# A change to a kernel

A Trainium2 kernel in raw Bass. Each change is traced through the code before it is run; then its result is given, and at the end why.

## The inputs

From the reference program:

~~~python
kernel_name = 'mk_seq_preln_d2_jaxref_r8_4f5690'
~~~

The reference program's inputs, by name, type and shape:

~~~text
L0_attn_x: float32 [4, 512, 256]
L0_attn_Wq: float32 [256, 256]
L0_attn_bq: float32 [256]
L0_attn_Wk: float32 [256, 256]
L0_attn_bk: float32 [256]
L0_attn_Wv: float32 [256, 256]
L0_attn_bv: float32 [256]
L0_attn_Wo: float32 [256, 256]
L0_attn_bo: float32 [256]
L0_ffn_router_w: float32 [256, 64]
L0_ffn_router_bias: float32 [64]
L0_ffn_wg: float32 [64, 256, 64]
L0_ffn_wu: float32 [64, 256, 64]
L0_ffn_wd: float32 [64, 64, 256]
L0_ffn_swg: float32 [2, 256, 256]
L0_ffn_swu: float32 [2, 256, 256]
L0_ffn_swd: float32 [2, 256, 256]
L1_attn_gamma: float32 [256]
L1_attn_beta: float32 [256]
L1_attn_W1: float32 [128, 256]
L1_attn_b1: float32 [128]
L1_attn_W2: float32 [64, 128]
L1_attn_b2: float32 [64]
L1_attn_W3: float32 [1, 64]
L1_attn_b3: float32 [1]
L1_attn_Wqkv: float32 [192, 256]
L1_attn_bqkv: float32 [192]
L1_attn_Wout: float32 [256, 64]
L1_attn_bout: float32 [256]
L1_ffn_weight: float32 [256, 256]
L1_ffn_scale_weight: float32 [256]
L1_ffn_bias: float32 [256]
~~~

## The kernel

This version passes the check below. Parts that the changes do not touch are left out, as marked.

~~~python
from contextlib import ExitStack
import concourse.bass as bass
from concourse import mybir
F32 = mybir.dt.float32
BF16 = mybir.dt.bfloat16
ALU = mybir.AluOpType
ACT = mybir.ActivationFunctionType
AX = mybir.AxisListType
P = 128
B, S, D = 4, 512, 256
N = B * S
TB = S // P
TILES = N // P
C = D // P
# ... lines 15 to 19 left out
HEADS1, HD1, KW = 32, 2, 64
G = HEADS1 // 4
KEEP = int(S * 0.1)
GONE = -3.0e38
OFF = float(2.0 ** 126)
# ... lines 25 to 32 left out
def pause(eng, k):
    eng.sem_inc(k.passed, 1)
# ... lines 35 to 38 left out
def everyone(ap):
    return ap.partition_broadcast(P)
class Kernel:
    def __init__(self, nc, ctx, ins, out):
        self.nc, self.ctx, self.i, self.out = nc, ctx, ins, out
    def sem(self, name):
        return self.ctx.enter_context(self.nc.semaphore(name))
# ... lines 46 to 50 left out
        def _(sp):
            for t in range(4):
                sp.dma_start(k.x[:, 4 * t:4 * t + 4, :],
                             k.i["L0_attn_x"].rearrange("b (t p) d -> b p t d", p=P)[t]).then_inc(x_in, 16)
            sp.wait_ge(x_in, 64)
        @block.gpsimd
        def _(pool):
            pool.memset(k.ident[:, :], 0.0).then_inc(ident_step, 1)
            pool.memset(k.identb[:, :], 0.0).then_inc(ident_step, 1)
            pool.wait_ge(ident_step, 2)
            for m in (k.ident, k.identb):
                pool.affine_select(out=m[:, :], in_=m[:, :], compare_op=ALU.not_equal, fill=1.0, base=0,
                                   pattern=[[-1, P]], channel_multiplier=1).then_inc(ident_step, 1)
            pool.wait_ge(ident_step, 4)
def row_statistics(k, tag, src):
    nc = k.nc
    tile_done, step, root = k.sem(tag + "_tile_done"), k.sem(tag + "_step"), k.sem(tag + "_root")
    with ExitStack() as local:
        def sb(name, shape, dt=F32):
            return local.enter_context(nc.sbuf_tensor(tag + name, shape, dt))
        stats = sb("stats", [P, TILES, 6])
        half, spread, var, std, r0, r1 = (sb(n, [P, TILES]) for n in ("half", "spread", "var", "std", "r0", "r1"))
        block = local.enter_context(nc.Block())
# ... lines 74 to 103 left out
        def _(act):
            act.wait_ge(step, 7)
            act.activation(std[:, :], var[:, :], ACT.Sqrt).then_inc(root, 1)
# ... lines 107 to 114 left out
def first_attention(k):
    nc = k.nc
    i = k.i
    UNITS = HEADS0 * TB
    loaded = k.sem("a0_loaded")
    normed, turned, xt_ready = k.sem("a0_normed"), k.sem("a0_turned"), k.sem("a0_xt_ready")
    qk_done, qk_ready, v_done, v_ready = (k.sem("a0_" + n) for n in ("qk_done", "qk_ready", "v_done", "v_ready"))
    scored, peak, exped, inverse, weighted, wt_done, wt_ready = (
        k.sem("a0_" + n) for n in ("scored", "peak", "exped", "inverse", "weighted", "wt_done", "wt_ready"))
    mixed, mixed_ready, out_done, out_step = (k.sem("a0_" + n) for n in ("mixed", "mixed_ready", "out_done", "out_step"))
    with ExitStack() as local:
        def sb(name, shape, dt=F32):
            return local.enter_context(nc.sbuf_tensor("a0" + name, shape, dt))
# ... lines 128 to 134 left out
        negpeak, total, inv = (sb(n, [P, UNITS]) for n in ("negpeak", "total", "inv"))
# ... lines 136 to 138 left out
        tmp = sb("tmp", [P, 2, S])
        bank = local.enter_context(nc.psum_tensor("a0bank", [P, 8, 512], F32))
        xflat = k.x[:, :, :].rearrange("p t d -> p (t d)")
        block = local.enter_context(nc.Block())
        @block.sync
        def _(sp):
            sp.dma_start(wq[:, :, :], chunked(i["L0_attn_Wq"])).then_inc(loaded, 16)
            sp.dma_start(wk[:, :, :], chunked(i["L0_attn_Wk"])).then_inc(loaded, 16)
            sp.dma_start(wv[:, :, :], chunked(i["L0_attn_Wv"])).then_inc(loaded, 16)
            sp.dma_start(wo[:, :, :], i["L0_attn_Wo"].rearrange("(c p) n -> p c n", p=P)).then_inc(loaded, 16)
            for m in range(2):
                sp.dma_start(bq[:, m:m + 1], column(i["L0_attn_bq"][m * P:(m + 1) * P])).then_inc(loaded, 16)
                sp.dma_start(bk[:, m:m + 1], column(i["L0_attn_bk"][m * P:(m + 1) * P])).then_inc(loaded, 16)
            sp.dma_start(bv[:, :], everyone(i["L0_attn_bv"])).then_inc(loaded, 16)
            sp.dma_start(bo[:, :], everyone(i["L0_attn_bo"])).then_inc(loaded, 16)
# ... lines 154 to 160 left out
        def _(ve):
            ve.wait_ge(loaded, LOADED)
            with ve.Fori(0, B) as b:
# ... lines 164 to 185 left out
                for h in range(2):
                    at = b * (TB * D) + h * S
# ... lines 188 to 203 left out
        def _(act):
            act.wait_ge(loaded, LOADED)
            with act.Fori(0, B) as b:
# ... lines 207 to 214 left out
                for u in range(UNITS):
# ... lines 216 to 218 left out
                    act.activation(w[:, u % 2, :], bank[:, 2 + u % 2, :], ACT.Exp, bias=negpeak[:, u:u + 1],
                                   scale=0.5, accum_out=total[:, u:u + 1]).then_inc(exped, 1)
# ... lines 221 to 284 left out
def router(k):
    nc, i = k.nc, k.i
    loaded, set_up = k.sem("r_loaded"), k.sem("r_set_up")
    normed, turned, xt_ready = k.sem("r_normed"), k.sem("r_turned"), k.sem("r_xt_ready")
    logit_done, logit_ready, logit_turned = k.sem("r_logit_done"), k.sem("r_logit_ready"), k.sem("r_logit_turned")
    step, exped, comb_turned, comb_ready, stored = (k.sem("r_" + n) for n in (
        "step", "exped", "comb_turned", "comb_ready", "stored"))
    PAD = EXPERTS + 8
    with ExitStack() as local:
        def sb(name, shape, dt=F32):
            return local.enter_context(nc.sbuf_tensor("r" + name, shape, dt))
# ... lines 296 to 301 left out
        negpeak, total, inv = sb("negpeak", [P, TB]), sb("total", [P, TB]), sb("inv", [P, TB])
# ... lines 303 to 306 left out
        bank = local.enter_context(nc.psum_tensor("rbank", [P, 8, 512], F32))
        block = local.enter_context(nc.Block())
# ... lines 309 to 322 left out
        def _(pool):
            pool.memset(cap[:, 0:TOPK], -GONE).then_inc(set_up, 1)
            pool.memset(cap[:, TOPK:8], GONE).then_inc(set_up, 1)
            pool.memset(ones[:, :], 1.0).then_inc(set_up, 1)
# ... lines 327 to 412 left out
def experts(k):
    nc, i = k.nc, k.i
    H = N // 2
    R = 4
# ... lines 417 to 421 left out
    with ExitStack() as local:
        def sb(name, shape, dt=F32):
            return local.enter_context(nc.sbuf_tensor("e" + name, shape, dt))
# ... lines 425 to 434 left out
        block = local.enter_context(nc.Block())
# ... lines 436 to 442 left out
        def fetch(sp, tile, r, use, half, shared=None):
# ... lines 444 to 463 left out
        def _(sp):
            with sp.Fori(0, 2) as half:
                with sp.Fori(0, EXPERTS // 2 // R) as m:
                    for r in range(R):
                        fetch(sp, m * R + r, r, half * (2 * HT) + m * (2 * R) + 2 * r + 2, half)
                for r in range(R):
                    t = EXPERTS // 2 + r
                    fetch(sp, t, r, half * (2 * HT) + 2 * t + 2, half, shared=r)
# ... lines 472 to 507 left out
        def _(act):
            with act.Fori(0, 2 * HT) as t:
                for q in range(2):
                    act.wait_ge(hidden_done, t * 4 + 2 * q + 1)
                    act.wait_ge(scaled, t * 2 + q + 1)
                    act.activation(sg[:, q, :], gu[:, 2 * q, :], ACT.Silu).then_inc(gated, 1)
        @block.vector
        def _(ve):
            ve.sem_inc(scaled, 2)
            with ve.Fori(0, 2) as half:
# ... lines 518 to 533 left out
                for z in range(4):
                    at = half * (N // 2 // P * D) + z * 512
# ... lines 536 to 541 left out
def turn_weights_once(k):
    nc, i = k.nc, k.i
    loaded, scaled, turned, ready = (k.sem("w_" + n) for n in ("loaded", "scaled", "turned", "ready"))
    with ExitStack() as local:
        def sb(name, shape, dt=F32):
            return local.enter_context(nc.sbuf_tensor("w" + name, shape, dt))
# ... lines 548 to 550 left out
        wfs, scale = sb("wfs", [P, C, D]), sb("scale", [P, C])
        bank = local.enter_context(nc.psum_tensor("wbank", [P, 8, 512], F32))
        block = local.enter_context(nc.Block())
        wqkv = i["L1_attn_Wqkv"]
        @block.sync
        def _(sp):
            sp.dma_start(w1[:, :], i["L1_attn_W1"]).then_inc(loaded, 16)
            sp.dma_start(w2[:, :], i["L1_attn_W2"]).then_inc(loaded, 16)
            sp.dma_start(wqk[:, :], wqkv[0:P, :]).then_inc(loaded, 16)
            sp.dma_start(wv[:, :], wqkv[P:P + KW, :]).then_inc(loaded, 16)
            sp.dma_start(wout[:, :, :], i["L1_attn_Wout"].rearrange("(o p) n -> p o n", p=P)).then_inc(loaded, 16)
            sp.dma_start(wf[:, :, :], i["L1_ffn_weight"].rearrange("(o p) n -> p o n", p=P)).then_inc(loaded, 16)
            for o in range(2):
                sp.dma_start(scale[:, o:o + 1],
                             column(i["L1_ffn_scale_weight"][o * P:(o + 1) * P])).then_inc(loaded, 16)
        @block.vector
        def _(ve):
            ve.wait_ge(loaded, 128)
            for o in range(2):
                ve.tensor_scalar(wfs[:, o, :], wf[:, o, :], scale[:, o:o + 1], None, ALU.mult).then_inc(scaled, 1)
# ... lines 571 to 582 left out
        def _(pe):
            pe.wait_ge(loaded, 128)
            pe.wait_ge(scaled, 2)
            for dst, src, rows in turns():
                mm = pe.transpose(dst, src, k.ident[0:rows, 0:rows])
            mm.then_inc(turned, 1)
        @block.scalar
        def _(act):
# ... lines 591 to 593 left out
            for z in range(2):
                for c in range(C):
                    for d in range(HD1):
                        at = z * KW
# ... lines 598 to 606 left out
def keep_normalised(k):
    nc = k.nc
    normed, added = k.sem("y_normed"), k.sem("y_added")
    with nc.Block() as block:
        @block.vector
        def _(ve):
            xf, yf = (a[:, :, :].rearrange("p t d -> p (t d)") for a in (k.x, k.y))
            with ve.Fori(0, TILES) as t:
                at = bass.ds(t * D, D)
                ve.tensor_scalar(yf[:, at], xf[:, at], k.mean[:, bass.ds(t, 1)], k.rstd[:, bass.ds(t, 1)],
                                 ALU.subtract, ALU.mult).then_inc(normed, 1)
            with ve.Fori(0, TILES // 2) as t:
                at = bass.ds(t * 2 * D, 2 * D)
# ... lines 620 to 622 left out
def second_projections(k):
    nc, i = k.nc, k.i
    loaded, filled, wiped = k.sem("p_loaded"), k.sem("p_filled"), k.sem("p_wiped")
    normed, turned, xt_ready = k.sem("p_normed"), k.sem("p_turned"), k.sem("p_xt_ready")
# ... lines 627 to 629 left out
    with ExitStack() as local:
        def sb(name, shape, dt=F32):
            return local.enter_context(nc.sbuf_tensor("p" + name, shape, dt))
# ... lines 633 to 639 left out
        bank = local.enter_context(nc.psum_tensor("pbank", [P, 8, 512], F32))
        block = local.enter_context(nc.Block())
        scratch = (k.q_dram, k.k_dram)
        @block.sync
        def _(sp):
# ... lines 645 to 647 left out
            for z in range(2):
                byhead = i["L1_attn_bqkv"][z * KW:(z + 1) * KW].rearrange("(g c d a) -> c d g a", g=G, c=4, a=1)
                for c in range(4):
                    for d in range(HD1):
                        at = (c * HD1 + d) * G
# ... lines 653 to 659 left out
            with sp.Fori(0, B) as b:
                for z in range(2):
                    sp.wait_ge(parted, b * 8 + 4 * z + 4)
                    pause(sp, k)
                    for c in range(4):
                        at = 32 * c + ROW0
# ... lines 666 to 671 left out
        def _(pool):
            pool.memset(fill[:, 0, :], 0.0).then_inc(filled, 1)
            pool.memset(fill[:, 1, :], 1.0).then_inc(filled, 1)
# ... lines 675 to 703 left out
        def _(act):
            act.wait_ge(loaded, 16 * 20)
            with act.Fori(0, B) as b:
                for c in range(C):
                    act.wait_ge(turned, b * C + c + 1)
                    act.activation(xt[:, c, :], bank[:, c, :], ACT.Identity, bias=beta[:, c:c + 1],
                                   scale=gamma[:, c:c + 1]).then_inc(xt_ready, 1)
# ... lines 711 to 715 left out
        def _(pe):
            with pe.Fori(0, B) as b:
                pe.wait_ge(normed, b * TB + TB)
                for c in range(C):
                    for j in range(TB):
                        mm = transpose_features(pe, k, bank[:, c, :], rows, j, c)
                    mm.then_inc(turned, 1)
# ... lines 723 to 726 left out
                for z in range(2):
                    for c in range(C):
                        mm = pe.matmul(bank[0:KW, 4 + z, :], k.wqkvt[:, c, z * KW:(z + 1) * KW], xt[:, c, :],
                                       start=c == 0, stop=c == C - 1)
                    mm.then_inc(qk_done, 1)
                for j in range(TB):
                    for c in range(C):
                        mm = pe.matmul(bank[:, 3, j * KW:(j + 1) * KW], xt[:, c, j * P:(j + 1) * P],
                                       k.wqkvt[:, c, 2 * KW:3 * KW], start=c == 0, stop=c == C - 1)
# ... lines 736 to 739 left out
STEP_I = 8
STEPS = P // STEP_I
def pairwise(k):
    nc, i = k.nc, k.i
    ROUNDS = -(-KEEP // 8)
    assert ROUNDS == STEPS // 2 - 1
    R = 4
    PER = 3 * ROUNDS + 2
    AHEAD1 = 2 * R
    AHEAD2 = 2
    AHEAD3 = R
# ... lines 751 to 756 stand in the diff
        w3, b2, b3 = sb("w3", [P, 1]), sb("b2", [P, 1]), sb("b3", [P, 1])
        bands = sb("bands", [P, STEPS * 34])
        top = sb("top", [P, 2])
        window = sb("window", [P, R, 32])
        shift = sb("shift", [P, R, 4, 2])
        unit1 = sb("unit1", [P, R, STEP_I, S])
        unit2 = sb("unit2", [P, 2, 4, S])
        offdiag = sb("offdiag", [P, TB, S])
# ... lines 765 to 770 stand in the diff
        plus = k.hplus[:, :].rearrange("p (n c x) -> p n c x", c=4, x=32)
        maskf = k.mask[:, :, :].rearrange("p t s -> p (t s)")
        capf = cap[:, :, :].rearrange("p r e -> p (r e)")
        offf = offdiag[:, :, :].rearrange("p t s -> p (t s)")
        @block.sync
        def _(sp):
            for z in range(2):
                sp.dma_start(w3[z * KW:(z + 1) * KW, :], i["L1_attn_W3"].rearrange("o (g a) -> (o g) a", a=1)).then_inc(loaded, 16)
                sp.dma_start(b2[z * KW:(z + 1) * KW, :], column(i["L1_attn_b2"])).then_inc(loaded, 16)
            sp.dma_start(b3[:, :], everyone(i["L1_attn_b3"])).then_inc(loaded, 16)
        @block.gpsimd
        def _(pool):
# ... lines 783 to 785 left out
            pool.memset(cap[:, :, :], -GONE).then_inc(made, 1)
            pool.memset(sim[:, :], 0.0).then_inc(set_up, 1)
            pool.wait_ge(made, 4)
            pool.memset(cap[:, ROUNDS - 1, KEEP - 8 * (ROUNDS - 1):8], GONE).then_inc(made, 1)
            for q, n, base in ((0, 1, (TB - 1) * P), (1, TB - 1, 0)):
                part = offdiag[:, q:q + n, :]
                pool.affine_select(out=part, in_=part, compare_op=ALU.not_equal, fill=0.0,
# ... lines 793 to 799 left out
            pool.tensor_scalar(bands[:, :].rearrange("p (r x) -> p r x", x=34)[:, :, 0:2],
                               top[:, :].unsqueeze(1).broadcast_to([P, STEPS, 2]), w3[:, 0:1], None,
                               ALU.mult).then_inc(set_up, 1)
            pool.wait_ge(set_up, 2)
            with pool.Fori(0, TILES) as n:
                with pool.Fori(0, STEPS // R) as m:
                    for u in range(R):
# ... lines 807 to 809 left out
                        pool.tensor_copy(shift[:, u, :, :].unsqueeze(1),
                                         plus[:, bass.ds(n, 1), :, bass.ds(m * (2 * R) + 2 * u, 2)]).then_inc(shifted, 1)
                        pool.wait_ge(summed, t + 1)
                        pause(pool, k)
                        pool.tensor_copy(window[:, u, :],
                                         bands[:, bass.ds(m * (32 * R) + 32 * u, 32)]).then_inc(windowed, 1)
        def first_layer(ve, b, t, u, extra=None):
# ... lines 817 to 819 left out
            for j in range(STEP_I):
                ve.tensor_scalar(unit1[:, u, j, :], k.hneg[:, bass.ds(b * S, S)],
                                 shift[:, u, j // 2, j % 2:j % 2 + 1], 0.0, ALU.add, ALU.max).then_inc(units, 1)
                if extra and j in extra:
                    extra[j]()
        def search_round(ve, r, done):
            def top8():
                ve.wait_ge(search, done)
                pause(ve, k)
                ve.max(best[:, :], work[:, :]).then_inc(search, 1)
            def capped():
                ve.wait_ge(search, done + 1)
                ve.tensor_tensor(cut[:, :], best[:, :], capf[:, bass.ds(r * 8, 8)], ALU.min).then_inc(search, 1)
            def taken():
                ve.wait_ge(search, done + 2)
                pause(ve, k)
                ve.match_replace(work[:, :], cut[:, :], work[:, :], GONE).then_inc(search, 1)
            return top8, capped, taken
        def begin_search(ve, n, q):
            ve.wait_ge(sim_out, n + 1)
            ve.wait_ge(search, n * PER + 1)
            pause(ve, k)
            ve.tensor_tensor(work[:, :], sim[:, :], offf[:, bass.ds(q * S, S)], ALU.mult).then_inc(search, 1)
        def end_search(ve, n):
            ve.wait_ge(search, n * PER + PER)
# ... lines 845 to 850 stand in the diff
            ve.sem_inc(search, 1)
            ve.wait_ge(set_up, 2)
            with ve.Fori(0, B) as b:
                with ve.Fori(0, TB) as q:
                    n = b * TB + q
                    t0, s0 = n * STEPS, n * PER + 2
# ... lines 857 to 862 left out
                    with ve.Fori(0, STEPS // R - 1) as m:
# ... lines 864 to 868 left out
            begin_search(ve, TILES, 0)
            for r in range(ROUNDS):
                for part in search_round(ve, r, TILES * PER + 2 + 3 * r):
# ... lines 872 to 881 stand in the diff
                    for v in range(2):
                        t = n * STEPS + m * 2 + v
                        for h in range(2):
                            act.wait_ge(products, t * 2 + h + 1 + AHEAD1)
                            act.wait_ge(summed, t + (AHEAD3 - 1))
                            act.activation(unit2[:, v, 2 * h:2 * h + 2, :], pre[:, h, :, :], ACT.Relu,
                                           bias=b2[:, 0:1]).then_inc(hidden, 1)
# ... lines 889 to 894 stand in the diff
                pe.wait_ge(hidden, t * 2 + h + 1)
                for c in range(2 * h, 2 * h + 2):
                    for s in range(2):
                        mm = pe.matmul(pre[s * KW:(s + 1) * KW, h, c % 2, :], k.w2t[:, :], unit1[:, u, 2 * c + s, :],
                                       start=True, stop=True)
                mm.then_inc(products, 1)
        def third_layer(pe, n, t, u, first=False):
            pe.wait_ge(windowed, t + 1)
            pe.wait_ge(hidden, t * 2 + 2 + AHEAD2)
            if first:
                pe.wait_ge(sim_out, n + 1)
            for c in range(4):
# ... lines 907 to 950 stand in the diff
        neg = sb("neg", [P, TB, 4])
# ... lines 952 to 975 stand in the diff
                    sp.wait_ge(masked, b * (8 * G) + 8 * g + 8)
                    pause(sp, k)
                    u = g % R
                    sp.dma_start(qs[:, u, :], qd[:, g * S:(g + 1) * S]).then_inc(q_in[u], 16)
                    sp.dma_start(ks[:, u, :], kd[:, g * S:(g + 1) * S]).then_inc(k_in[u], 16)
        @block.gpsimd
        def _(pool):
            pool.memset(peak_parts[:, :, :, :], 0.0).then_inc(set_up, 1)
            pool.memset(vg[:, :, :, :, :], 0.0).then_inc(set_up, 1)
            pool.wait_ge(set_up, 2)
            pool.memset(vg[:, :, :, :, 2:3], 1.0).then_inc(set_up, 1)
            vt = k.v[:, :, :].rearrange("p t (g c d) -> p t g c d", c=4, d=2)
            with pool.Fori(0, B) as b:
                for g in range(G):
                    pool.wait_ge(mixed, b * G + g + 1)
# ... lines 991 to 1000 stand in the diff
            pe.matmul(s1[:, n % 2, :], qs[32 * c:32 * c + 32, g % R, q * P:(q + 1) * P],
                      ks[32 * c:32 * c + 32, g % R, :], start=True, stop=True).then_inc(scored, 1)
        def turn_peaks(pe, it):
            pe.wait_ge(split, it * SPLIT + SPLIT + 1)
            pause(pe, k)
# ... lines 1006 to 1037 stand in the diff
            pe.sem_inc(mixed, 2)
# ... lines 1039 to 1111 stand in the diff
            ve.wait_ge(peak, it * U + U + 2)
            ve.wait_ge(peaks_turned, it + 1)
            ve.tensor_scalar(neg[:, :, :], peaks[:, :, :], -1.0, None, ALU.mult).then_inc(split, n.up())
            ve.wait_ge(split, n.now())
# ... lines 1116 to 1120 left out
            ve.wait_ge(split, n.now())
            ve.tensor_tensor(part(2), rest[:, :, :], part(1), ALU.subtract).then_inc(split, n.up())
            assert n.n == SPLIT
        def add_peaks(ve, it, g):
# ... lines 1125 to 1171 stand in the diff
        "loaded", "normed", "turned", "xt_ready", "done", "step"))
    stored = [k.sem(f"f_stored{z}") for z in range(2)]
    with ExitStack() as local:
        def sb(name, shape, dt=F32):
            return local.enter_context(nc.sbuf_tensor("f" + name, shape, dt))
        bias = sb("bias", [P, D])
        rows, xt = sb("rows", [P, 2, TB, D]), sb("xt", [P, 2, C, S])
        tmp = sb("tmp", [P, 2, TB, D])
        bank = local.enter_context(nc.psum_tensor("fbank", [P, 2, 4, 512], F32))
        xf = k.x[:, :, :].rearrange("p t d -> p (t d)")
        outs = k.out.rearrange("b (t p) d -> p b t d", p=P)
        block = local.enter_context(nc.Block())
        @block.sync
        def _(sp):
            sp.dma_start(bias[:, :], everyone(i["L1_ffn_bias"])).then_inc(loaded, 16)
            for b in range(B):
                sp.wait_ge(step, 4 * b + 4)
                sp.dma_start(outs[:, b, :, :], tmp[:, b % 2, :, :]).then_inc(stored[b % 2], 16)
            for z in range(2):
                sp.wait_ge(stored[z], 16 * B // 2)
        @block.vector
        def _(ve):
            ve.wait_ge(loaded, 16)
            for b in range(B + 1):
                if b < B:
                    if b >= 2:
                        ve.wait_ge(turned, 2 * b - 2)
                    for j in range(TB):
                        normalise_tile(ve, k, k.x, rows[:, b % 2, :, :], b, j).then_inc(normed, 1)
                if b:
# ... lines 1202 to 1205 left out
                    for h in range(2):
                        part = tmp[:, a % 2, 2 * h:2 * h + 2, :]
                        ve.tensor_tensor(part, bank[:, a % 2, 2 + h, :].rearrange("p (t n) -> p t n", t=2),
                                         bias[:, :].unsqueeze(1).broadcast_to([P, 2, D]), ALU.add).then_inc(step, 1)
                    ve.wait_ge(step, 4 * a + 2)
                    for h in range(2):
                        part = tmp[:, a % 2, 2 * h:2 * h + 2, :]
                        ve.tensor_tensor(part, part, k.x[:, a * TB + 2 * h:a * TB + 2 * h + 2, :],
                                         ALU.add).then_inc(step, 1)
        @block.scalar
        def _(act):
            for b in range(B):
                for c in range(C):
                    act.wait_ge(turned, b * C + c + 1)
                    if b >= 2:
                        act.wait_ge(done, b - 1)
                    act.activation(xt[:, b % 2, c, :], bank[:, b % 2, c, :], ACT.Copy).then_inc(xt_ready, 1)
        @block.tensor
        def _(pe):
            for b in range(B):
# ... lines 1226 to 1229 left out
                for c in range(C):
                    for j in range(TB):
                        mm = transpose_features(pe, k, bank[:, b % 2, c, :], rows[:, b % 2, :, :], j, c)
                    mm.then_inc(turned, 1)
# ... lines 1234 to 1239 left out
def build(nc, ins, out):
    with ExitStack() as ctx:
        k = Kernel(nc, ctx, ins, out)
        def sb(name, shape, dt=F32, of=ctx):
            return of.enter_context(nc.sbuf_tensor(name, shape, dt))
        k.x = sb("x", [P, TILES, D])
        k.ident, k.identb = sb("ident", [P, P]), sb("identb", [P, P], BF16)
        k.mean, k.rstd = sb("mean", [P, TILES]), sb("rstd", [P, TILES])
        k.passed = k.sem("passed")
# ... lines 1249 to 1252 left out
        with ExitStack() as local:
# ... lines 1254 to 1257 left out
        k.w1t, k.wqkvt, k.w2t = sb("w1t", [P, C, P]), sb("wqkvt", [P, C, 3 * KW]), sb("w2t", [P, KW])
        k.woutt, k.wft = sb("woutt", [KW, D]), sb("wft", [P, C, D])
        k.q_dram = nc.dram_tensor("q_parts", (B, P, G, S), BF16, kind="Internal").ap()
# ... lines 1261 to 1266 stand in the diff
            k.hneg, k.hplus = sb("hneg", [P, N], of=local), sb("hplus", [P, N], of=local)
            with ExitStack() as inner:
                k.y = sb("y", [P, TILES, D], of=inner)
                keep_normalised(k)
                row_statistics(k, "ln3", k.y)
# ... lines 1272 to 1277 stand in the diff
          "L0_attn_Wo", "L0_attn_bo", "L0_ffn_router_w", "L0_ffn_router_bias", "L0_ffn_wg", "L0_ffn_wu",
          "L0_ffn_wd", "L0_ffn_swg", "L0_ffn_swu", "L0_ffn_swd", "L1_attn_gamma", "L1_attn_beta", "L1_attn_W1",
          "L1_attn_b1", "L1_attn_W2", "L1_attn_b2", "L1_attn_W3", "L1_attn_b3", "L1_attn_Wqkv", "L1_attn_bqkv",
          "L1_attn_Wout", "L1_attn_bout", "L1_ffn_weight", "L1_ffn_scale_weight", "L1_ffn_bias"]
def kernel(**inputs):
# ... lines 1283 to 1291 left out
    out = nc.dram_tensor("out", (B, S, D), F32, kind="ExternalOutput").ap()
    build(nc, aps, out)
    return run_bass_kernel_spmd(nc, [arrays], core_ids=[0]).results[0]["out"]
~~~

## The check

Each version is built for the chip and then run in the instruction-level simulator with its race detector on. The run must end, and the outputs must be finite and agree with the reference within bounds. A version can fail by a data race, a semaphore race, a deadlock, NaN or inf, wrong values, a read of memory that it has not written, or a refusal by the build. The simulator fills memory that was never written with NaN and refuses most reads of bytes that still belong to an earlier tile.

## Change 1, to the kernel above

~~~diff
--- before.py
+++ after.py
@@ -751,6 +751,7 @@
     loaded, set_up, made = k.sem("s_loaded"), k.sem("s_set_up"), k.sem("s_made")
     shifted, windowed, units, products, hidden, summed, sim_out, search = (k.sem("s_" + n) for n in (
         "shifted", "windowed", "units", "products", "hidden", "summed", "sim_out", "search"))
+    mask_made, mask_turned, mask_kept = k.sem("s_mask_made"), k.sem("s_mask_turned"), k.sem("s_mask_kept")
     with ExitStack() as local:
         def sb(name, shape, dt=F32):
             return local.enter_context(nc.sbuf_tensor("s" + name, shape, dt))
@@ -765,6 +766,8 @@
         sim, work = sb("sim", [P, S]), sb("work", [P, S])
         best, cut = sb("best", [P, 8]), sb("cut", [P, 8])
         cap = sb("cap", [P, ROUNDS, 8])
+        mask_now = sb("mask_now", [P, S], BF16)
+        turned = local.enter_context(nc.psum_tensor("sturned", [P, 1024], BF16))
         pre = local.enter_context(nc.psum_tensor("spre", [P, 2, 2, 512], F32))
         simp = local.enter_context(nc.psum_tensor("ssims", [P, 512], F32))
         block = local.enter_context(nc.Block())
@@ -845,6 +848,8 @@
             pause(ve, k)
             ve.tensor_scalar(maskf[:, bass.ds(n * S, S)], work[:, :], GONE, -OFF, ALU.not_equal,
                              ALU.mult).then_inc(search, 1)
+            ve.wait_ge(mask_turned, n + 1)
+            ve.tensor_scalar(mask_now[:, :], work[:, :], GONE, -OFF, ALU.not_equal, ALU.mult).then_inc(mask_made, 1)
         @block.vector
         def _(ve):
             ve.sem_inc(units, R * STEP_I)
@@ -872,10 +877,16 @@
                     part()
             end_search(ve, TILES)
             ve.wait_ge(search, (TILES + 1) * PER + 1)
+            ve.wait_ge(mask_made, TILES + 1)
+        mask_tf = k.mask_t[:, :, :, :].rearrange("p t j s -> p (t j s)")
+        def keep_mask(act, n):
+            act.wait_ge(mask_turned, n + 2)
+            act.activation(mask_tf[:, bass.ds(n * S, S)], turned[:, 0:S], ACT.Copy).then_inc(mask_kept, 1)
         @block.scalar
         def _(act):
             act.sem_inc(hidden, AHEAD2)
             act.sem_inc(sim_out, 1)
+            act.sem_inc(mask_kept, 1)
             act.wait_ge(loaded, 80)
             with act.Fori(0, TILES) as n:
                 with act.Fori(0, STEPS // 2) as m:
@@ -889,6 +900,8 @@
                 act.wait_ge(summed, n * STEPS + STEPS + AHEAD3)
                 act.wait_ge(search, n * PER + 2)
                 act.activation(sim[:, :], simp[:, :], ACT.Identity, bias=b3[:, 0:1]).then_inc(sim_out, 1)
+                keep_mask(act, n)
+            keep_mask(act, TILES)
         def second_layer(pe, t, u):
             for h in range(2):
                 pe.wait_ge(units, t * STEP_I + (R * STEP_I + 4 * h + 4))
@@ -907,44 +920,59 @@
                 mm = pe.matmul(simp[32 * c:32 * c + 32, :], window[:, u, :], unit2[:, u % 2, c, :], start=first,
                                stop=False, skip_group_check=True)
             mm.then_inc(summed, 1)
+        def turn_mask(pe, n):
+            pe.wait_ge(mask_made, n + 1)
+            pe.wait_ge(mask_kept, n + 1)
+            for j in range(TB):
+                mm = pe.transpose(turned[:, j * P:(j + 1) * P], mask_now[:, j * P:(j + 1) * P], k.identb[:, :])
+            mm.then_inc(mask_turned, 1)
+        def tile(pe, n, more):
+            t0 = n * STEPS
+            for u in range(1, R):
+                second_layer(pe, t0 + u, u)
+                third_layer(pe, n, t0 + u - 1, u - 1, first=u == 1)
+            with pe.Fori(0, STEPS // R - 1) as m:
+                for u in range(R):
+                    t = t0 + m * R + (R + u)
+                    second_layer(pe, t, u)
+                    third_layer(pe, n, t - 1, (u - 1) % R)
+            if more:
+                second_layer(pe, t0 + STEPS, 0)
+            turn_mask(pe, n)
+            third_layer(pe, n, t0 + STEPS - 1, R - 1)
         @block.tensor
         def _(pe):
             pe.sem_inc(products, AHEAD1)
             pe.sem_inc(summed, AHEAD3)
+            pe.sem_inc(mask_turned, 1)
             pe.wait_ge(set_up, 2)
-            with pe.Fori(0, TILES) as n:
-                t0 = n * STEPS
-                for u in range(R):
-                    second_layer(pe, t0 + u, u)
-                    if u:
-                        third_layer(pe, n, t0 + u - 1, u - 1, first=u == 1)
-                with pe.Fori(0, STEPS // R - 1) as m:
-                    for u in range(R):
-                        t = t0 + m * R + (R + u)
-                        second_layer(pe, t, u)
-                        third_layer(pe, n, t - 1, (u - 1) % R)
-                third_layer(pe, n, t0 + STEPS - 1, R - 1)
+            second_layer(pe, 0, 0)
+            with pe.Fori(0, TILES - 1) as n:
+                tile(pe, n, True)
+            tile(pe, TILES - 1, False)
+            turn_mask(pe, TILES)
 def second_attention(k):
-    nc, i = k.nc, k.i
+    nc = k.nc
     U = 4 * TB
-    loaded, set_up = k.sem("a1_loaded"), k.sem("a1_set_up")
-    q_in, k_in = ([k.sem(f"a1_{n}{r}") for r in range(4)] for n in ("q_in", "k_in"))
-    v_in = k.sem("a1_v_in")
-    mask_in, mask_turned, mask_ready = (k.sem("a1_" + n) for n in ("mask_in", "mask_turned", "mask_ready"))
+    R = 4
+    set_up = k.sem("a1_set_up")
+    q_in, k_in = ([k.sem(f"a1_{n}{r}") for r in range(R)] for n in ("q_in", "k_in"))
+    v_in, mask_in = k.sem("a1_v_in"), k.sem("a1_mask_in")
     scored, peak, split, peaks_turned, q_ready = (k.sem("a1_" + n) for n in (
         "scored", "peak", "split", "peaks_turned", "q_ready"))
     masked, exped, mixed, mixed_ready, mixed_turned, normal = (k.sem("a1_" + n) for n in (
         "masked", "exped", "mixed", "mixed_ready", "mixed_turned", "normal"))
-    ao_turned, ao_ready, out_done, out_step = (k.sem("a1_" + n) for n in ("ao_turned", "ao_ready", "out_done", "out_step"))
     SPLIT = 5
+    LASTG = B * G - 1
+    UNITS_AT = (3, 3, 3, 3, 2, 2, 0, 0)
+    assert sum(UNITS_AT) == U
+    NORMAL_AT = sum(UNITS_AT[:5])
     with ExitStack() as local:
         def sb(name, shape, dt=F32):
             return local.enter_context(nc.sbuf_tensor("b" + name, shape, dt))
-        R = 4
         qs, ks = sb("qs", [P, R, S], BF16), sb("ks", [P, R, S], BF16)
         qm = sb("qm", [P, 2, S], BF16)
         vg = sb("vg", [P, 2, TB, 4, 32])
-        mask_t = sb("mask_t", [P, TB, S], BF16)
         junk = sb("junk", [P, 2, S], BF16)
         peaks = sb("peaks", [P, TB, 4])
         rest = sb("rest", [P, TB, 4])
@@ -952,24 +980,20 @@
         peak_parts = sb("peak_parts", [P, TB, 4, 32], BF16)
         pt = sb("pt", [P, 2, 4, TB, S])
         mixed_s = sb("mixed_s", [P, S])
+        inv = sb("inv", [P, TB, 4])
         mask_s = sb("mask_s", [P, TB, S], BF16)
-        inv = sb("inv", [P, TB, 4])
-        ao = sb("ao", [P, TB, KW])
-        ao_t = sb("ao_t", [KW, S])
-        bout = sb("bout", [P, D])
-        tmp = sb("tmp", [P, 2, S])
         s1 = local.enter_context(nc.psum_tensor("bs1", [P, 2, 512], F32))
         s2 = local.enter_context(nc.psum_tensor("bs2", [P, 2, 2, 512], F32))
         om = local.enter_context(nc.psum_tensor("bom", [P, 512], F32))
         misc = local.enter_context(nc.psum_tensor("bmisc", [P, 512], F32))
         miscb = misc[:, :].bitcast(BF16)
         block = local.enter_context(nc.Block())
-        xf = k.x[:, :, :].rearrange("p t d -> p (t d)")
         maskf = k.mask[:, :, :].rearrange("p t s -> p (t s)")
+        mask_t = k.mask_t[:, :, :, :].rearrange("p t j s -> p j t s")
         parts_flat = peak_parts[:, :, :, :].rearrange("p q c r -> p q (c r)")
+        ao_groups = k.ao[:, :, :].rearrange("p t (g c d) -> p t g c d", c=4, d=HD1)
         @block.sync
         def _(sp):
-            sp.dma_start(bout[:, :], everyone(i["L1_attn_bout"])).then_inc(loaded, 16)
             with sp.Fori(0, B) as b:
                 qd, kd = (a.rearrange("b p g s -> (b p) (g s)")[bass.ds(b * P, P), :] for a in (k.q_dram, k.k_dram))
                 for g in range(G):
@@ -991,10 +1015,10 @@
                     pause(pool, k)
                     pool.tensor_copy(vg[:, g % 2, :, :, 0:2],
                                      vt[:, bass.ds(b * TB, TB), g, :, :]).then_inc(v_in, 1)
-        def scores1(pe, b, it, g, n):
+        def scores1(pe, it, g, n):
             c, q = divmod(n, TB)
             if n == 0:
-                uses = b * (16 * G // R) + (g // R * 16 + 16)
+                uses = (it - g % R) * (16 // R) + 16
                 pe.wait_ge(q_in[g % R], uses)
                 pe.wait_ge(k_in[g % R], uses)
             pe.wait_ge(peak, it * U + n + 1)
@@ -1006,32 +1030,50 @@
             for q in range(TB):
                 mm = pe.transpose(miscb[:, q * P:(q + 1) * P], parts_flat[:, q, :], k.identb[:, :])
             mm.then_inc(peaks_turned, 1)
-        def scores2(pe, it, g, n):
+        def scores2(pe, b, it, g, n):
             c, h = divmod(n, 2)
             if n == 0:
                 pe.wait_ge(q_ready, it + 1)
             pe.wait_ge(exped, it * 8 + n + 1)
             for z in range(2):
                 j = 2 * h + z
-                pe.matmul(s2[:, n % 2, z, :], k.identb[:, :], mask_t[:, j, :], start=True, stop=False)
-                mm = pe.matmul(s2[:, n % 2, z, :], ks[32 * c:32 * c + 32, g % R, j * P:(j + 1) * P],
-                               qm[32 * c:32 * c + 32, g % 2, :], start=False, stop=True)
+                pe.matmul(s2[:, n % 2, z, :], ks[32 * c:32 * c + 32, g % R, j * P:(j + 1) * P],
+                          qm[32 * c:32 * c + 32, g % 2, :], start=True, stop=False)
+                mm = pe.matmul(s2[:, n % 2, z, :].rearrange("p (t s) -> p t s", t=TB), k.identb[:, :],
+                               mask_t[:, j, bass.ds(b * TB + 1, TB), :], start=False, stop=True)
             mm.then_inc(masked, 1)
-        def mix(pe, it, g):
-            pe.wait_ge(exped, it * 8 + 8 + 2)
-            pe.wait_ge(v_in, it + 1)
-            pe.wait_ge(mixed_ready, it + 1)
-            for j in range(TB):
-                for c in range(4):
-                    mm = pe.matmul(om[32 * c:32 * c + 32, :], vg[:, g % 2, j, c, :], pt[:, g % 2, c, j, :],
-                                   start=j == 0, stop=j == TB - 1, skip_group_check=True)
-            mm.then_inc(mixed, 1)
-        def turn_mixed(pe, it):
+        def mix(pe, it, g, j):
+            if j == 0:
+                pe.wait_ge(v_in, it + 1)
+                pe.wait_ge(mixed_ready, it + 1)
+            pe.wait_ge(exped, it * 8 + (7 if j < 2 else 8) + 2)
+            for c in range(4):
+                mm = pe.matmul(om[32 * c:32 * c + 32, :], vg[:, g % 2, j, c, :], pt[:, g % 2, c, j, :],
+                               start=j == 0, stop=j == TB - 1, skip_group_check=True)
+            if j == TB - 1:
+                mm.then_inc(mixed, 1)
+        def turn_mixed(pe, it, peaks_added):
             pe.wait_ge(mixed_ready, it + 2)
-            pe.wait_ge(q_ready, it + 1)
+            pe.wait_ge(q_ready, peaks_added)
             for q in range(TB):
                 mm = pe.transpose(misc[:, q * P:(q + 1) * P], mixed_s[:, q * P:(q + 1) * P], k.ident[:, :])
             mm.then_inc(mixed_turned, 1)
+        def group_on_tensor(pe, b, g, first, last):
+            it = b * G + g
+            n1 = 0
+            for n in range(8):
+                if n == 7 and not last:
+                    pe.wait_ge(normal, it * 2 + 1)
+                    turn_peaks(pe, it + 1)
+                scores2(pe, b, it, g, n)
+                if n < TB and not first:
+                    mix(pe, it - 1, (g - 1) % G, n)
+                if not last:
+                    for _ in range(UNITS_AT[n]):
+                        scores1(pe, it + 1, (g + 1) % G, n1)
+                        n1 += 1
+                if n == 5 and not first:
+                    turn_mixed(pe, it - 1, it + 1)
         @block.tensor
         def _(pe):
             pe.sem_inc(masked, 8 * R)
@@ -1039,73 +1081,59 @@
             pe.sem_inc(mixed_turned, 1)
             pe.sem_inc(peaks_turned, 1)
             pe.wait_ge(set_up, 3)
-            with pe.Fori(0, B) as b:
-                t0 = b * G
-                pe.wait_ge(mask_in, b + 1)
-                for j in range(TB):
-                    pe.wait_ge(mask_ready, b * TB + j + 1)
-                    pe.wait_ge(normal, b * (2 * G) + 1)
-                    pause(pe, k)
-                    for q in range(TB):
-                        mm = pe.transpose(miscb[:, q * P:(q + 1) * P], mask_s[:, q, j * P:(j + 1) * P], k.identb[:, :])
-                    mm.then_inc(mask_turned, 1)
-                for n in range(U):
-                    scores1(pe, b, t0, 0, n)
-                pe.wait_ge(mask_ready, b * TB + TB + 1)
-                turn_peaks(pe, t0)
+            for n in range(U):
+                scores1(pe, 0, 0, n)
+            turn_peaks(pe, 0)
+            for g in range(G):
+                group_on_tensor(pe, 0, g, g == 0, False)
+            with pe.Fori(1, B - 1) as b:
                 for g in range(G):
-                    for n in range(8):
-                        scores2(pe, t0 + g, g, n)
-                        if g < G - 1:
-                            scores1(pe, b, t0 + g + 1, g + 1, 2 * n)
-                            scores1(pe, b, t0 + g + 1, g + 1, 2 * n + 1)
-                    mix(pe, t0 + g, g)
-                    turn_mixed(pe, t0 + g)
-                    if g < G - 1:
-                        pe.wait_ge(normal, (t0 + g) * 2 + 3)
-                        turn_peaks(pe, t0 + g + 1)
-                pe.wait_ge(normal, (t0 + G) * 2 + 1)
-                pause(pe, k)
-                for q in range(TB):
-                    mm = pe.transpose(misc[0:KW, q * P:(q + 1) * P], ao[:, q, :], k.ident[:, :])
-                mm.then_inc(ao_turned, 1)
-                pe.wait_ge(ao_ready, b + 1)
-                for q in range(TB):
-                    mm = pe.matmul(s1[:, q // 2, (q % 2) * D:(q % 2) * D + D], ao_t[:, q * P:(q + 1) * P],
-                                   k.woutt[:, :], start=True, stop=True)
-                mm.then_inc(out_done, 1)
-                pe.wait_ge(out_step, b * 4 + 2)
+                    group_on_tensor(pe, b, g, False, False)
+            for g in range(G):
+                group_on_tensor(pe, B - 1, g, False, g == G - 1)
+            for j in range(TB):
+                mix(pe, LASTG, G - 1, j)
+            pe.wait_ge(normal, LASTG * 2 + 1)
+            turn_mixed(pe, LASTG, B * G)
+        def group_on_scalar(act, b, g, first):
+            it = b * G + g
+            for n in range(8):
+                c, h = divmod(n, 2)
+                act.wait_ge(masked, it * 8 + n + 1 + 8 * R)
+                if n == 0:
+                    act.wait_ge(mixed, it + 1)
+                act.activation(pt[:, g % 2, c, 2 * h:2 * h + 2, :], s2[:, n % 2, :, :], ACT.Exp,
+                               scale=HD1 ** -0.5).then_inc(exped, 1)
+                if n == 4 and not first:
+                    take_mixed(act, it - 1)
+        def take_mixed(act, it):
+            act.wait_ge(mixed, it + 3)
+            act.wait_ge(mixed_turned, it + 1)
+            act.activation(mixed_s[:, :], om[:, :], ACT.Copy).then_inc(mixed_ready, 1)
         @block.scalar
         def _(act):
             act.sem_inc(exped, 2)
             act.sem_inc(mixed_ready, 1)
-            act.sem_inc(mask_ready, 1)
-            with act.Fori(0, B) as b:
-                t0 = b * G
-                for j in range(TB):
-                    act.wait_ge(mask_turned, b * TB + j + 1)
-                    act.activation(mask_t[:, j, :], miscb[:, 0:S], ACT.Copy).then_inc(mask_ready, 1)
+            for g in range(G):
+                group_on_scalar(act, 0, g, g == 0)
+            with act.Fori(1, B) as b:
                 for g in range(G):
-                    for n in range(8):
-                        c, h = divmod(n, 2)
-                        act.wait_ge(masked, (t0 + g) * 8 + n + 1 + 8 * R)
-                        if n == 0:
-                            act.wait_ge(mixed, t0 + g + 1)
-                        act.activation(pt[:, g % 2, c, 2 * h:2 * h + 2, :], s2[:, n % 2, :, :], ACT.Exp,
-                                       scale=HD1 ** -0.5).then_inc(exped, 1)
-                    act.wait_ge(mixed, t0 + g + 3)
-                    act.wait_ge(mixed_turned, t0 + g + 1)
-                    act.activation(mixed_s[:, :], om[:, :], ACT.Copy).then_inc(mixed_ready, 1)
-                act.wait_ge(ao_turned, b + 1)
-                act.activation(ao_t[:, :], misc[0:KW, :], ACT.Copy).then_inc(ao_ready, 1)
-        def find_peaks(ve, b, it, g, n):
+                    group_on_scalar(act, b, g, False)
+            take_mixed(act, LASTG)
+        def fetch_masks(ve, b):
+            ve.wait_ge(peak, b * (G * U) + 2)
+            ve.tensor_copy(mask_s[:, :, :].rearrange("p t s -> p (t s)"),
+                           maskf[:, bass.ds(b * (TB * S) + S, TB * S)]).then_inc(mask_in, 1)
+            ve.wait_ge(mask_in, b + 1)
+        def find_peak(ve, it, n):
             c, q = divmod(n, TB)
             if n == 0:
                 ve.wait_ge(split, it * SPLIT + 1)
             ve.wait_ge(scored, it * U + n + 1)
+            ve.wait_ge(peak, it * U + n + 1)
             pause(ve, k)
-            ve.tensor_tensor_reduce(junk[:, n % 2, :], s1[:, n % 2, :], mask_s[:, q, :], 1.0, GONE, ALU.add, ALU.max,
-                                    peaks[:, q, c:c + 1]).then_inc(peak, 1)
+            ve.tensor_tensor_reduce(junk[:, n % 2, :], s1[:, n % 2, :], mask_s[:, q, :],
+                                    1.0, GONE, ALU.add, ALU.max, peaks[:, q, c:c + 1]).then_inc(peak, 1)
         def split_peaks(ve, it):
             n = Tally(it, SPLIT, 1)
             part = lambda z: peak_parts[:, :, :, z]
@@ -1125,47 +1153,101 @@
             ve.wait_ge(peaks_turned, it + 2)
             ve.wait_ge(masked, it * 8 + 8 * R - 8)
             ve.tensor_tensor(qm[:, g % 2, :], miscb[:, 0:S], qs[:, g % R, :], ALU.add).then_inc(q_ready, 1)
-        def normalise(ve, it, g):
+        def normalise(ve, b, it, g):
             ve.wait_ge(mixed_turned, it + 2)
             o = misc[:, :].rearrange("p (q c r) -> p q c r", q=TB, c=4)
+            ve.wait_ge(normal, it * 2 + 1)
             ve.reciprocal(inv[:, :, :], o[:, :, :, 2]).then_inc(normal, 1)
             ve.wait_ge(normal, it * 2 + 2)
-            ve.tensor_tensor(ao[:, :, 8 * g:8 * g + 8].rearrange("p q (c d) -> p q c d", c=4), o[:, :, :, 0:2],
-                             inv[:, :, :].unsqueeze(3).broadcast_to([P, TB, 4, 2]), ALU.mult).then_inc(normal, 1)
+            ve.tensor_tensor(ao_groups[:, bass.ds(b * TB, TB), g, :, :], o[:, :, :, 0:2],
+                             inv[:, :, :].unsqueeze(3).broadcast_to([P, TB, 4, HD1]), ALU.mult).then_inc(normal, 1)
+        def group_on_vector(ve, b, g, first, last):
+            it = b * G + g
+            last_b, last_g = (b, g - 1) if g else (b - 1, G - 1)
+            next_b, next_g = (b, g + 1) if g < G - 1 else (b + 1, 0)
+            if g == G - 1 and not last:
+                fetch_masks(ve, next_b)
+            for n in range(U + 1):
+                if n == NORMAL_AT and not first:
+                    normalise(ve, last_b, it - 1, last_g)
+                if n < U and not last:
+                    find_peak(ve, it + 1, n)
+            if not last:
+                split_peaks(ve, it + 1)
+                add_peaks(ve, it + 1, next_g)
         @block.vector
         def _(ve):
             ve.sem_inc(peak, 2)
             ve.sem_inc(split, 1)
             ve.sem_inc(normal, 1)
             ve.wait_ge(set_up, 3)
+            fetch_masks(ve, 0)
+            for n in range(U):
+                find_peak(ve, 0, n)
+            split_peaks(ve, 0)
+            add_peaks(ve, 0, 0)
+            for g in range(G):
+                group_on_vector(ve, 0, g, g == 0, False)
+            with ve.Fori(1, B - 1) as b:
+                for g in range(G):
+                    group_on_vector(ve, b, g, False, False)
+            for g in range(G):
+                group_on_vector(ve, B - 1, g, False, g == G - 1)
+            normalise(ve, B - 1, LASTG, G - 1)
+            ve.wait_ge(normal, B * G * 2 + 1)
+def second_output(k):
+    nc = k.nc
+    loaded, ao_turned, ao_ready, out_done, step = (k.sem("o_" + n) for n in (
+        "loaded", "ao_turned", "ao_ready", "out_done", "step"))
+    with ExitStack() as local:
+        ao_t = local.enter_context(nc.sbuf_tensor("oao_t", [KW, 2, S], F32))
+        bout = local.enter_context(nc.sbuf_tensor("obout", [P, D], F32))
+        tmp = local.enter_context(nc.sbuf_tensor("otmp", [P, 2, 2, S], F32))
+        turned = local.enter_context(nc.psum_tensor("oturned", [P, 2, 512], F32))
+        out = local.enter_context(nc.psum_tensor("oout", [P, 2, 2, 512], F32))
+        block = local.enter_context(nc.Block())
+        @block.sync
+        def _(sp):
+            sp.dma_start(bout[:, :], everyone(k.i["L1_attn_bout"])).then_inc(loaded, 16)
+        @block.tensor
+        def _(pe):
+            for b in range(B + 1):
+                if b < B:
+                    if b >= 2:
+                        pe.wait_ge(ao_ready, b - 1)
+                    for q in range(TB):
+                        mm = pe.transpose(turned[0:KW, b % 2, q * P:(q + 1) * P], k.ao[:, b * TB + q, :], k.ident[:, :])
+                    mm.then_inc(ao_turned, 1)
+                if b:
+                    pe.wait_ge(ao_ready, b)
+                    if b >= 3:
+                        pe.wait_ge(step, 4 * (b - 3) + 2)
+                    for q in range(TB):
+                        mm = pe.matmul(out[:, (b - 1) % 2, q // 2, (q % 2) * D:(q % 2) * D + D],
+                                       ao_t[:, (b - 1) % 2, q * P:(q + 1) * P], k.woutt[:, :], start=True, stop=True)
+                    mm.then_inc(out_done, 1)
+        @block.scalar
+        def _(act):
+            for b in range(B):
+                act.wait_ge(ao_turned, b + 1)
+                if b >= 2:
+                    act.wait_ge(out_done, b - 1)
+                act.activation(ao_t[:, b % 2, :], turned[0:KW, b % 2, :], ACT.Copy).then_inc(ao_ready, 1)
+        @block.vector
+        def _(ve):
             ve.wait_ge(loaded, 16)
-            with ve.Fori(0, B) as b:
-                t0 = b * G
-                ve.tensor_copy(mask_s[:, :, :].rearrange("p t s -> p (t s)"),
-                               maskf[:, bass.ds(b * (TB * S) + S, TB * S)]).then_inc(mask_in, 1)
-                ve.wait_ge(mask_in, b + 1)
-                for n in range(U):
-                    find_peaks(ve, b, t0, 0, n)
-                split_peaks(ve, t0)
-                add_peaks(ve, t0, 0)
-                for g in range(G):
-                    if g < G - 1:
-                        for n in range(U):
-                            find_peaks(ve, b, t0 + g + 1, g + 1, n)
-                        split_peaks(ve, t0 + g + 1)
-                    normalise(ve, t0 + g, g)
-                    if g < G - 1:
-                        add_peaks(ve, t0 + g + 1, g + 1)
+            for b in range(B):
                 ve.wait_ge(out_done, b + 1)
+                ve.wait_ge(step, 4 * b)
                 for h in range(2):
-                    ve.tensor_tensor(tmp[:, h, :].rearrange("p (t n) -> p t n", t=2),
-                                     s1[:, h, :].rearrange("p (t n) -> p t n", t=2),
-                                     bout[:, :].unsqueeze(1).broadcast_to([P, 2, D]), ALU.add).then_inc(out_step, 1)
-                ve.wait_ge(out_step, b * 4 + 2)
+                    ve.tensor_tensor(tmp[:, b % 2, h, :].rearrange("p (t n) -> p t n", t=2),
+                                     out[:, b % 2, h, :].rearrange("p (t n) -> p t n", t=2),
+                                     bout[:, :].unsqueeze(1).broadcast_to([P, 2, D]), ALU.add).then_inc(step, 1)
+                ve.wait_ge(step, 4 * b + 2)
                 for h in range(2):
-                    at = bass.ds(b * (TB * D) + h * S, S)
-                    ve.tensor_tensor(xf[:, at], xf[:, at], tmp[:, h, :], ALU.add).then_inc(out_step, 1)
-                ve.wait_ge(out_step, b * 4 + 4)
+                    x = k.x[:, b * TB + 2 * h:b * TB + 2 * h + 2, :].rearrange("p t d -> p (t d)")
+                    ve.tensor_tensor(x, x, tmp[:, b % 2, h, :], ALU.add).then_inc(step, 1)
+            ve.wait_ge(step, 4 * B)
 def last_layer(k):
     nc, i = k.nc, k.i
     loaded, normed, turned, xt_ready, done, step = (k.sem("f_" + n) for n in (
@@ -1261,6 +1343,8 @@
         k.k_dram = nc.dram_tensor("k_parts", (B, P, G, S), BF16, kind="Internal").ap()
         k.v = sb("v", [P, TILES, KW])
         k.mask = sb("mask", [P, TILES + 1, S], BF16)
+        k.mask_t = sb("mask_t", [P, TILES + 1, TB, P], BF16)
+        k.ao = sb("ao", [P, TILES, KW])
         turn_weights_once(k)
         row_statistics(k, "ln2", k.x)
         with ExitStack() as local:
@@ -1272,6 +1356,7 @@
                 second_projections(k)
             pairwise(k)
         second_attention(k)
+        second_output(k)
         row_statistics(k, "ln4", k.x)
         last_layer(k)
 INPUTS = ["L0_attn_x", "L0_attn_Wq", "L0_attn_bq", "L0_attn_Wk", "L0_attn_bk", "L0_attn_Wv", "L0_attn_bv",
~~~

### Trace

**Step 1. Hunks in order.**
- `pairwise`: semaphores `mask_made`, `mask_turned`, `mask_kept`; SBUF `mask_now` [128,512] BF16; PSUM `turned` [128,1024] BF16.
- `end_search`: a second `tensor_scalar` from `work` into `mask_now`. The vector tail gains a wait.
- Scalar: `keep_mask` copies `turned` into `k.mask_t`.
- Tensor: `turn_mask` is added, and the second layer of the next tile's step 0 moves ahead of the last third layer.
- `second_attention`: mask transposes, output projection and `i` go. Tensor, scalar and vector are pipelined one group deep. `mask_t` is read as [p, j, t, s] and `k.ao` is written.
- `second_output`: new block with five semaphores, `ao_t`, `bout`, `tmp` and two PSUM tensors.
- `build`: `k.mask_t` (17408 B) and `k.ao` (4096 B), plus the call.

**Step 2. Space.** Pairwise PSUM is `turned` 1 bank + `pre` 4 + `simp` 1 = 6 of 8. `second_attention` keeps 2+4+1+1 = 8. `second_output` uses 2+4 = 6. In SBUF the printed persistent tensors are near 66 KiB. Pairwise adds `unit1` 64 KiB, `unit2` 16, `hneg`/`hplus` 16, `offdiag` 8 and about 9 more, for roughly 180 KiB against about 208. Attention adds about 88 KiB. Semaphores grow by one net (8 added, 7 removed).

**Step 3. Mask handshake.** `mask_turned` and `mask_kept` start at 1.
- n=0: `end_search` waits `mask_turned` 1 and makes `mask_made` 1. `turn_mask(0)` waits `mask_made` 1 and `mask_kept` 1, then makes `mask_turned` 2. `keep_mask(0)` waits 2 and makes `mask_kept` 2.
- n=7: `end_search` waits 8, which is `turn_mask(6)` complete.
- n=16: `turn_mask(TILES)` waits `mask_made` 17 and `mask_kept` 17, and `keep_mask(TILES)` waits `mask_turned` 18. Sixteen loop trips plus one give exactly these totals.

The transpose is BF16 in and BF16 out, with 128-wide even runs in one bank, which is the form the Trainium skill's PSUM page describes as landing at its own addresses.

**Step 4. Can `begin_search(n+1)` overwrite `work` under the new read?** The new read increments `mask_made`, not `search`. `begin_search` waits `sim_out` n+2. The scalar engine gives that only after `summed` n*16+16+4, which needs the last `third_layer` of tile n. The tensor queue has `turn_mask(pe, n)` and its `wait_ge(mask_made, n + 1)` ahead of that layer. The chain orders the read before the write.

**Step 5. Does the moved `second_layer(pe, t0 + STEPS, 0)` lock up?**
- `hidden`: it needs 2(t0+16)+h+1, and tile n's Relus supply 2(t0+16)+2.
- Pool: the window for t0+15 needs `summed` t0+16, which is 4 initial plus third layers through t0+11, already issued.
- Vector: units of the next tile's step 0 must come before `begin_search(n+1)`, because `sim_out` n+2 now depends on this second layer. Lines 857 to 862 are left out, so that order cannot be read. This stays a residual risk.
- In the last tile `more` is False, so no units are awaited that do not exist.

**Step 6. End of the pairwise block.** `keep_mask(act, TILES)` is the last scalar instruction and nobody waits for `mask_kept` 18. It reads `turned`, the first PSUM tensor, whose bank `s1` probably takes. `scores1` waits only for DMA, `peak` and `set_up`. Its safety rests on the `Block` exit; the barrier described for this stack is a drain plus wait on each engine, and the Trainium skill's PSUM page says drain waits for the engine to go fully idle. That closes it if `Block` uses that barrier, which no printed line shows. The written `mask_t` tile 16 is also covered by later `exped` counts, since ScalarE is strict FIFO.

**Step 7. Mask layout and the accumulation.** `turned[p, j*128+s]` is `mask_now[s, j*128+p]`, so `mask_t[p, n, j, s]` holds key p of chunk j and query s. The moving operand `mask_t[:, j, bass.ds(b*TB+1, TB), :]` is [128,4,128], matching the rearranged 512 columns. Tile b*4+1+q is the right one, since slot 0 is the dummy search. `start=True` has moved to the first matmul of the pair, and the sum is the same.

**Step 8. Input counts.** `uses` for it=13, g=5 is (13-1)*4+16 = 64; the old formula gives 32+16+16 = 64. At the crossing it=8, g=0 it is 48, equal to 32+0+16.

**Step 9. Group pipeline, it=0, 9 and 31.** Scores1 units run 3,3,3,3,2,2, so all 16 are issued by n=5, ahead of `turn_mixed`. Unit 15 needs `peak` it'*16+16, meaning finds 0 to 13. The vector engine puts `normalise` at n=14, after find 13, so there is no cycle.
- it=9, n=0..3: `mix(8)` waits `exped` 64+7+2 = 73, exps 0..6 of group 8, which covers c=3, h=0. For j≥2 it waits 74.
- Scalar: after exp 4, `take_mixed(8)` waits `mixed` 11 = 2+9, given by `mix(8)`, and `mixed_turned` 9.
- n=5: `turn_mixed(8, 10)` waits `q_ready` 10, so `add_peaks(9)` has finished with `misc`.
- n=7: `turn_peaks(10)` waits `normal` 19 = 1+18, `normalise(8)` complete. `misc` alternates safely.
- it=0 skips all of these through `first`.
- it=31: after `mix(31)`, `normal` 63 is reached by `normalise(30)`, and `q_ready` 32 is the total. The vector tail waits 65 = 1+64.

**Step 10. Slot reuse.** `pt`: exp n=0 of `it` waits `mixed` it+1, so `mix(it-2)` is done. `om`: mix waits `mixed_ready` it+1. `qm`: `add_peaks(it+1)` waits `masked` 8it+32, scores2 of it-1. `mask_s`: `fetch_masks` waits `peak` b*128+2, every find of the former batch, then waits its own `mask_in`. `junk` and `inv` have explicit waits.

**Step 11. `second_output`.** For b=2 the transpose waits `ao_ready` 1 and the scalar copy waits `out_done` 1. The matmul for batch 2 (b=3) waits `step` 2, the bank reads of batch 0. Vector waits `step` 4b before reusing `tmp` and ends on 16. `k.ao` columns 8g..8g+7 are all written beforehand. The `x` slices match the old offsets.

**Step 12. Weighing.** No count, layout or bank use fails. The riskiest access is the overwrite of `work` after the new read, closed by `turn_mask` standing before the last `third_layer`. Residual risks are the unseen vector order of step 5 (deadlock) and the unwaited last scalar copy of step 6 (race). The forecast is that the version passes.

Verdict before the run: it passes the check (chance of passing: 72 in 100).

### Result

The version passed the check.

## Why change 1 passed

A near version failed with a data race:

~~~text
PsumBankConflict: PSUM bank conflict (core 0): PE WRITE(bmisc) and the earlier DVE READ(bmisc) both use PSUM bank 7, partitions 0-31, and nothing orders them: the earlier instruction is DVE instruction #4648 and engine PE is only synchronized with DVE instructions through #4646.
Prior Instruction I-10204 : DVE TensorTensor wait:S[a1_normal]>=62 out=[dt.float32@ao_set+816:[[1024, 128], [64, 4], [1, 8]]] in=[dt.float32@bmisc_set:[[512, 128], [32, 16], [1, 2]], dt.float32@binv_set:[[16, 128], [1, 16], [0, 2]]] op=AluOpType.mult  update:S[a1_normal]++1
[cut]
~~~

From that version to this one (the hunks that bear on the fault; 6 others are left out):

~~~diff
--- before.py
+++ after.py
@@ -1093,4 +1094,5 @@
             for j in range(TB):
                 mix(pe, LASTG, G - 1, j)
+            pe.wait_ge(normal, LASTG * 2 + 1)
             turn_mixed(pe, LASTG, B * G)
         def group_on_scalar(act, b, g, first):
~~~

The thin place is `misc` (`bmisc`, bank 7) at the end of `second_attention`. `normalise` for it=30 reads it on VectorE; `turn_mixed(pe, LASTG, B * G)` then overwrites it on TensorE.

In earlier groups, `turn_mixed` for `it` waits `q_ready` it+2. `add_peaks` for it+1 supplies that after `normalise` for it-1 in vector order. At the end no further `add_peaks` exists. The argument `B * G` asks for 32, given by `add_peaks` for it=31, which precedes `normalise` for it=30. `mixed_ready` does not cover that vector read either.

`pe.wait_ge(normal, LASTG * 2 + 1)` closes the gap. It asks for 63, and `normal` starts at 1 and gains two per group, so 63 needs both operations of it=30.

The near version lacks this line. Its message names a PE write of `bmisc` against a DVE multiply waiting `a1_normal` >= 62 = 30*2+2. Output offset 816 = 12*64+48 is b=3, g=6, so it=30.

The rule comes from the message and from the PSUM page: accesses by two engines to one bank and quadrant must be ordered. The new `mask_s` copy is not what the message concerns.

On a chip. No chip run of this version is shown, and a pass in the simulator leaves that open.

The trace in hindsight. Step 9 decided it: it recounted "`normal` 63 is reached by `normalise(30)`", though it did not say that `q_ready` 32 leaves that read uncovered, and step 12 named the `work` overwrite as riskiest instead.

Step 9 is false in "it=0 skips all of these through `first`". The `normal` wait and `turn_peaks` stand under `if n == 7 and not last`, so at it=0 `turn_peaks(pe, 1)` runs after a wait for 1, met by the initial increment. Step 7 is inexact in "`start=True` has moved to the first matmul of the pair": it was on the first matmul before too, and the change swaps the order of the mask matmul and the score matmul.

Step 5 rested on left-out vector lines, and step 6 on a guess about the `Block` exit. The pass settles, for the simulator, that neither deadlock nor race arose there. It does not show which mechanism orders the block exit.

To carry over. When a loop is pipelined and its last item is peeled off, recheck each wait that protected a shared PSUM bank only through the next item's work, and count whether the final wait value still covers the last reader.
